# A change to a kernel

A Trainium2 kernel in raw Bass. Each change is traced through the code before it is run; then its result is given, and at the end why.

## The kernel

This version passes the check below. Parts that the changes do not touch are left out, as marked.

~~~python
from contextlib import ExitStack
import concourse.bass as bass
from concourse import mybir
F32 = mybir.dt.float32
BF16 = mybir.dt.bfloat16
ALU = mybir.AluOpType
ACT = mybir.ActivationFunctionType
AX = mybir.AxisListType
P = 128
B, L, D = 4, 1024, 256
NH, HD = 16, 16
S = 77
HID = 1024
KD = D // P
TT = L // P
HALF = 512
HT = HID // P
NG = 4
GH = NH // NG
PARTS = 3
Q_PART = [0, 0, 0, 1, 1, 2]
K_PART = [0, 1, 2, 0, 1, 0]
STACK = len(Q_PART) * HD
LN_EPS, Z_EPS = 1e-5, 1e-5
W_BLK = 16
CB = L // W_BLK
T = S + W_BLK - 1
BIG = 1e30
N_STAGE = 10
DC = D + 1
def attention_steps():
    return [(g, qc, kt) for g in range(NG) for qc in range(L // HALF) for kt in range((qc + 1) * HALF // P)]
def norm_units(kind, b):
    return ([("stats", kind, b, i) for i in range(4)] + [("variance", kind, b), ("rstd", kind, b)]
            + [("normal", kind, b, i) for i in range(4)])
def make_plan():
    ns = len(attention_steps())
    pace = 38
    front = lambda b: norm_units("x", b) + [("turn_x", b, i) for i in range(4)] + [("qk", b, i) for i in range(8)]
    back = lambda b: norm_units("student", b) + [("turn_s", b, i) for i in range(4)] + [("dist", b, i) for i in range(2)]
    values = lambda b: [("value", b, i) for i in range(TT // 2)]
    plan = [("context", b) for b in range(B)] + [("w_exp", i) for i in range(4)]
    plan += front(0) + values(0) + [("scores", 0, 0)]
    for b in range(B):
        fill = (back(b - 1) if b else []) + (front(b + 1) if b + 1 < B else [])
        done = 0
        for n in range(ns):
            if n + 1 < ns:
                plan.append(("scores", b, n + 1))
            plan.append(("products", b, n))
            upto = min(len(fill), max(0, (n - 1) * pace // (ns - 4)))
            plan += fill[done:upto]
            done = max(done, upto)
        assert done == len(fill)
        if b + 1 < B:
            plan += values(b + 1) + [("scores", b + 1, 0)]
        plan += [("wo", b, i) for i in range(TT // 2)]
    plan += back(B - 1)
    plan += [("w1", i) for i in range(4)] + [("warp",)]
    def ready(b):
        return ([("along", b, i) for i in range(TT // 2)] + norm_units("ffn", b)
                + [("turn_f", b, i) for i in range(4)])
    plan += ready(0)
    for b in range(B):
        plan += [("hidden", b, 0, m) for m in range(HT)]
        more = ready(b + 1) if b + 1 < B else []
        for m in range(HT):
            plan.append(("hidden", b, 1, m))
            plan += more[m * len(more) // HT:(m + 1) * len(more) // HT]
        plan += [("out", b, i) for i in range(TT // 2)]
    return plan
ITEM_KINDS = ("context", "w_exp", "turn_x", "qk", "value", "wo", "turn_s", "dist", "w1", "along", "turn_f", "out")
def layer(nc, x, ctx_in, Wq, Wk, Wv, Wo, W_exp, b_exp, up_w, up_b, down_w, W_con, b_con, down_b, out):
    steps = attention_steps()
    NS = len(steps)
    diag = [n for n, (g, qc, kt) in enumerate(steps) if kt * P >= qc * HALF]
    last_of = [n for n, (g, qc, kt) in enumerate(steps) if (kt + 1) * P == (qc + 1) * HALF]
    NO = len(last_of)
    def span(n):
        g, qc, kt = steps[n]
        q0 = max(qc * HALF, kt * P)
        return q0, (qc + 1) * HALF - q0
    plan = make_plan()
    item_of = {u: k for k, u in enumerate(u for u in plan if u[0] in ITEM_KINDS)}
    norm_of = {u[1:3]: k for k, u in enumerate(u for u in plan if u[0] == "variance")}
    def made(*unit):
        return item_of[unit] + 1
    def bank(*unit):
        return item_of[unit] % 2
    qk_dram = nc.dram_tensor("qk_parts", (B, 2, PARTS, D, L), BF16, kind="Internal").ap()
    dist_dram = nc.dram_tensor("dist", (B, S, L), F32, kind="Internal").ap()
    path_dram = nc.dram_tensor("path", (B, S, L), F32, kind="Internal").ap()
    mix_dram = nc.dram_tensor("mix", (HID, DC), F32, kind="Internal").ap()
    with ExitStack() as ctx:
        def sb(name, shape, dt=F32):
            return ctx.enter_context(nc.sbuf_tensor(name, shape, dt))
        def sem(name):
            return ctx.enter_context(nc.semaphore(name))
        X = sb("X", [P, B, TT, D])
        CTX = sb("CTX", [S, B, D])
        CTXT = sb("CTXT", [P, B, KD, S])
        AA = sb("AA", [S, B])
        IDENT = sb("IDENT", [P, P])
        ONES = sb("ONES", [P, S])
        MASK = sb("MASK", [P, P])
        WQKV = sb("WQKV", [P, KD, 3 * D])
        WOP = sb("WOP", [P, 2, D])
        BIAS = sb("BIAS", [P, D])
        BIAS2 = sb("BIAS2", [P, D])
        UPB = sb("UPB", [P, HT])
        BEFF = sb("BEFF", [P, HT])
        BEXP = sb("BEXP", [P, 8])
        ZT = sb("ZT", [P, HALF // 32])
        MIXA = sb("MIXA", [P, 8, DC])
        MIXT = sb("MIXT", [P, 4, DC])
        W1R = sb("W1R", [P, 8, DC])
        W2E = sb("W2E", [P, HT, DC])
        COEF = sb("COEF", [P, 2 * N_STAGE, 4, 4])
        STATS = sb("STATS", [P, TT, 6])
        MV = sb("MV", [P, TT, 2])
        VE = sb("VE", [P, TT])
        SD = sb("SD", [P, TT])
        RS = sb("RS", [P, TT])
        CORNER = sb("CORNER", [P, 1])
        START = sb("START", [P, 1])
        MIN2 = sb("MIN2", [P, CB])
        MOVE = sb("MOVE", [P, CB + 1])
        ENTER = sb("ENTER", [P, CB])
        XN = sb("XN", [P, TT, D])
        XNT = sb("XNT", [P, KD, L])
        ARENA = sb("ARENA", [P, ARENA_WORDS])
        at = [0]
        def view(words, dt=F32):
            a = ARENA[:, at[0]:at[0] + words]
            at[0] += words
            assert at[0] <= ARENA_WORDS, at[0]
            return a if dt == F32 else a.bitcast(dt)
        QP = view(2 * 2 * PARTS * L // 2, BF16).rearrange("p (m s c t) -> p m s c t", m=2, s=2, c=PARTS)
        at[0] = 0
        SNT = view(KD * L).rearrange("p (k t) -> p k t", k=KD)
        SQT = view(KD * L).rearrange("p (k t) -> p k t", k=KD)
        DSQ = view(L)
        DN = view(L)
        QST = view(2 * GH * L // 2, BF16).rearrange("p (u j t) -> p u j t", u=2, j=GH)
        KST = view(2 * GH * L // 2, BF16).rearrange("p (u j t) -> p u j t", u=2, j=GH)
        V1 = view(TT * NH * 32).rearrange("p (t h e) -> p t h e", t=TT, h=NH)
        A = view(2 * GH * HALF).rearrange("p (u j q) -> p u j q", u=2, j=GH)
        ONT = view(2 * L).rearrange("p (g t) -> p g t", g=2)
        TR = view(HALF).rearrange("p (t e) -> p t e", e=32)
        TB = view(2 * HALF).rearrange("p (q t e) -> p q t e", q=2, e=32)
        R1 = view(HALF)
        WE = A
        at[0] = 0
        DSK = view(T * CB).rearrange("p (t c) -> p t c", t=T)
        at[0] = 0
        PATH = view((T + 1) * (CB + 1)).rearrange("p (t c) -> p t c", t=T + 1)
        RSK = view((T + 1) * (CB + 1)).rearrange("p (t c) -> p t c", t=T + 1)
        LEFT_BACK = view(T * (CB + 1)).rearrange("p (t c) -> p t c", t=T)
        LEFT = LEFT_BACK[:, ::-1, ::-1]
        CODE_BACK = view((T + 1) * (CB + 1)).rearrange("p (t c) -> p t c", t=T + 1)
        CODE = CODE_BACK[:, ::-1]
        M2 = DSK
        UPM = CODE[:, 0:T, 0:CB]
        at[0] = 0
        HGE = view(2 * HT * HALF).rearrange("p (u m t) -> p u m t", u=2, m=HT)
        OUTB = view(2 * 2 * D).rearrange("p (u t d) -> p u t d", u=2, t=2)
        XFT = [XNT, view(KD * L).rearrange("p (k t) -> p k t", k=KD)]
        XB = view(TT * D).rearrange("p (t d) -> p t d", t=TT)
        PT = view(B * L)[0:S].rearrange("p (b t) -> p b t", b=B)
        W1E = MIXA.rearrange("p r d -> p (r d)")[:, 0:KD * HID].rearrange("p (k h) -> p k h", k=KD)
        psS = ctx.enter_context(nc.psum_tensor("psS", [P, 2, 2, HALF], F32))
        psO = ctx.enter_context(nc.psum_tensor("psO", [P, 2, HALF], F32))
        psW = ctx.enter_context(nc.psum_tensor("psW", [P, 2, HALF], F32))
        s_const = sem("s_const")
# ... lines 175 to 180 left out
        s_ready = sem("s_ready")
# ... lines 182 to 198 left out
        s_dist_out = sem("s_dist_out")
        s_dsk0 = sem("s_dsk0")
        s_dsk_in = sem("s_dsk_in")
        s_pre = sem("s_pre")
        s_row = sem("s_row")
        s_move = sem("s_move")
        s_enter = sem("s_enter")
        s_mark = sem("s_mark")
        s_path_out = sem("s_path_out")
        s_pt_in = sem("s_pt_in")
# ... lines 209 to 213 left out
        LAYOUT = {"A": (P, 1), "C": (16, 8), "D": (2, 64), "B": (1, P)}
        UP = [("A", [0, 1, 2]), ("C", [3, 4, 5]), ("D", [6, 7, 8]), ("B", [9])]
        DOWN = [(name, list(reversed(stages))) for name, stages in reversed(UP)]
        LOWBIT = {"A": 0, "C": 3, "D": 6, "B": 7}
        def pieces(name, dram, n):
            hi, lo = LAYOUT[name]
            if lo == 1:
                return [(0, P, dram.rearrange("(p r) c -> p r c", r=n))]
            v = dram.rearrange("(h r l) c -> h l r c", h=hi, r=n)
            return [(h * lo, lo, v[h]) for h in range(hi)]
        block = ctx.enter_context(nc.Block())
        @block.sync
        def _(sp):
# ... lines 227 to 238 left out
            def parts_out(b, m):
                for i in range(2):
                    sp.wait_ge(s_split, b * 8 + 4 * m + 2 * i + 2)
                    dst = qk_dram[b, i].rearrange("c (m p) t -> m p c t", m=2)[m]
                    sp.dma_start(dst, QP[:, m, i]).then_inc(s_parts_out, 16)
                sp.wait_ge(s_parts_out, b * 64 + 32 * (m + 1))
            def stack_in(b, g):
                if b * NG + g >= 2:
                    sp.wait_ge(s_qk, (b * NG + g - 1) * 2 * NS // NG)
                for slot in range(len(Q_PART)):
                    rows = slice(slot * HD, (slot + 1) * HD)
                    for i, (dst, part) in enumerate(((QST, Q_PART), (KST, K_PART))):
                        src = qk_dram[b, i, part[slot]].rearrange("(g j d) t -> g d j t", g=NG, j=GH)[g]
                        sp.dma_start(dst[rows, g % 2], src).then_inc(s_stack[g % 2], 16)
            def dist_out(b):
                sp.wait_ge(s_dn, b * 2 + 2)
                sp.dma_start(dist_dram[b], DN[0:S]).then_inc(s_dist_out, 16)
# ... lines 256 to 259 left out
            for b in range(B):
                stack_in(b, 2)
                if b:
# ... lines 263 to 269 left out
            sp.wait_ge(s_dsk0, 1)
            sp.wait_ge(s_dist_out, 16 * B)
            dist_v = dist_dram.rearrange("b i (w c) -> w b i c", w=W_BLK)
            for w in range(W_BLK):
                sp.dma_start(DSK[w:w + 97:32, w:w + S], dist_v[w]).then_inc(s_dsk_in, 16)
            sp.wait_ge(s_mark, T + 1)
            path_v = path_dram.rearrange("b i (w c) -> w b i c", w=W_BLK)
            for w in range(W_BLK):
                sp.dma_start(path_v[w], PATH[w:w + 97:32, w:w + S, 0:CB]).then_inc(s_path_out, 16)
            sp.wait_ge(s_path_out, 16 * W_BLK)
            sp.dma_start(PT, path_dram.rearrange("b i t -> i b t")).then_inc(s_pt_in, 16)
# ... lines 281 to 287 left out
        def _(pool):
            n_const = [0]
            def const(ins):
                ins.then_inc(s_const, 1)
                n_const[0] += 1
# ... lines 293 to 296 left out
            const(pool.memset(CORNER[:], BIG))
# ... lines 298 to 312 left out
            def load(dst, src):
                pool.dma_start(dst, src).then_inc(s_mix_dma, 16)
                n_dma[0] += 16
            def loaded():
                pool.wait_ge(s_mix_dma, n_dma[0])
            def mixed():
                pool.wait_ge(s_mix, n_mix[0])
            def mix(ins):
                ins.then_inc(s_mix, 1)
                n_mix[0] += 1
            for u, (plan, w) in enumerate(((UP, up_w), (DOWN, down_w))):
                for name, stages in plan:
# ... lines 325 to 343 left out
                        def halves(t):
                            return t[:, :, 0:width].rearrange("p (a x c) d -> p x a c d", x=2, c=c_n)
# ... lines 346 to 373 left out
        @block.scalar
        def _(act):
            for u in plan:
                kind = u[0]
                if kind == "variance":
                    act.wait_ge(s_var, norm_of[u[1:]] + 1)
                    nc.scalar.activation(SD[:], VE[:], ACT.Sqrt).then_inc(s_sd, 1)
                elif kind == "qk":
                    _, b, i = u
                    m, s, h = i // 4, (i // 2) % 2, i % 2
                    if i == 0 and b >= 2:
                        act.wait_ge(s_dist_out, 16 * (b - 1))
                    act.wait_ge(s_ready, made(*u))
                    nc.scalar.activation(QP[:, m, s, 0, h * HALF:(h + 1) * HALF], psW[:, bank(*u)], ACT.Copy,
                                         scale=0.25 if s == 0 else 1.0).then_inc(s_part1, 1)
                elif kind == "scores":
                    _, b, n = u
                    q0, N = span(n)
                    G = b * NS + n
                    for a in range(2):
                        act.wait_ge(s_qk, 2 * G + a + 1)
                        if G >= 2 and a == 0:
                            act.wait_ge(s_av, G - 1)
                        nc.scalar.activation(A[:, G % 2, 2 * a:2 * a + 2, 0:N], psS[:, a, :, 0:N],
                                             ACT.Square).then_inc(s_sq, 1)
                elif kind == "turn_s":
                    _, b, i = u
                    h, k = i // 2, i % 2
                    act.wait_ge(s_free, made(*u))
                    nc.scalar.activation(SQT[:, k, h * HALF:(h + 1) * HALF], SNT[:, k, h * HALF:(h + 1) * HALF],
                                         ACT.Square).then_inc(s_sqt, 1)
                elif kind == "dist":
                    _, b, h = u
                    act.wait_ge(s_free, made(*u))
                    nc.scalar.activation(DN[0:S, h * HALF:(h + 1) * HALF], DSQ[0:S, h * HALF:(h + 1) * HALF],
                                         ACT.Sqrt).then_inc(s_dn, 1)
                elif kind == "hidden":
                    _, b, h, m = u
                    n = h * HT + m
                    if m == 0 and b:
                        act.wait_ge(s_ready, made("out", b - 1, 2 * h + 1))
                    act.wait_ge(s_hid, b * 2 * HT + n + 1)
                    nc.scalar.activation(HGE[:, h, m], psS[:, (n % 4) // 2, n % 2], ACT.Gelu,
                                         bias=BEFF[:, m:m + 1]).then_inc(s_gelu, 1)
        @block.vector
        def _(dve):
            n_vec = [0]
            def vec(ins):
                ins.then_inc(s_vec, 1)
                n_vec[0] += 1
            def settled():
                dve.wait_ge(s_vec, n_vec[0])
# ... lines 426 to 433 left out
            def mask(b, n):
                dve.wait_ge(s_sq, 2 * (b * NS + n) + 2)
                blk = A[:, (b * NS + n) % 2, :, 0:P]
                nc.vector.tensor_tensor(out=blk, in0=blk, in1=MASK[:].unsqueeze(1).to_broadcast([P, GH, P]),
                                        op=ALU.mult).then_inc(s_mask, 1)
            def heads_out(b, n):
                g, qc, kt = steps[n]
                o = b * NO + last_of.index(n)
                dve.wait_ge(s_av, b * NS + n + 1)
                nc.vector.transpose(TR.rearrange("p t e -> p (t e)"), psO[:, o % 2]).then_inc(s_o_read, 1)
                dve.wait_ge(s_o_read, o + 1)
                vec(nc.vector.tensor_scalar(ZT[:], TR[:, :, HD], Z_EPS, None, ALU.add))
                settled()
                vec(nc.vector.reciprocal(ZT[:], ZT[:]))
                settled()
                vec(nc.vector.tensor_tensor(out=TB[:, qc, :, HD * (g % 2):HD * (g % 2 + 1)], in0=TR[:, :, 0:HD],
                                            in1=ZT[:].unsqueeze(2).to_broadcast([P, HALF // 32, HD]), op=ALU.mult))
                settled()
                if g % 2:
                    nc.vector.transpose(ONT[:, g // 2, qc * HALF:(qc + 1) * HALF],
                                        TB[:, qc].rearrange("p t e -> p (t e)")).then_inc(s_ont, 1)
            def forward():
                for t in range(T):
                    dve.wait_ge(s_row, t + 1)
                    above, row = RSK[:, t], RSK[:, t + 1]
                    nc.vector.tensor_tensor(out=MIN2[:], in0=above[:, 1:CB + 1], in1=above[:, 0:CB], op=ALU.min).then_inc(s_pre, 1)
                    nc.vector.stream_shuffle(row[:, 0:1], above[:, CB:CB + 1], FROM_LEFT).then_inc(s_pre, 1)
                    dve.wait_ge(s_pre, 2 * t + 2)
                    nc.vector.tensor_tensor_scan(row[:, 1:CB + 1], MIN2[:], DSK[:, t], row[:, 0:1],
                                                 ALU.min, ALU.add).then_inc(s_row, 1)
                dve.wait_ge(s_row, T + 1)
            def moves():
                up, dg = RSK[:, 0:T, 1:CB + 1], RSK[:, 0:T, 0:CB]
                vec(nc.vector.tensor_tensor(out=M2, in0=up, in1=dg, op=ALU.min))
                vec(nc.vector.tensor_tensor(out=UPM, in0=up, in1=dg, op=ALU.is_lt))
                vec(nc.vector.memset(CODE[:, T], 1.0))
                vec(nc.vector.memset(CODE[:, 0:T, CB], 0.0))
                vec(nc.vector.memset(LEFT[:, :, CB], 0.0))
                settled()
                vec(nc.vector.tensor_scalar(UPM, UPM, -2.0, 1.0, ALU.mult, ALU.add))
                vec(nc.vector.tensor_tensor(out=LEFT[:, :, 0:CB], in0=M2, in1=RSK[:, 1:T + 1, 0:CB], op=ALU.is_gt))
                settled()
                vec(nc.vector.scalar_tensor_tensor(out=CODE[:, 0:T, 0:CB], in0=LEFT[:, :, 0:CB], scalar=0.0, in1=UPM,
                                                   op0=ALU.is_equal, op1=ALU.mult))
                vec(nc.vector.memset(PATH[:, T], 0.0))
                settled()
                nc.vector.tensor_copy(PATH[:, T, CB:CB + 1], START[:]).then_inc(s_mark, 1)
                vec(nc.vector.stream_shuffle(LEFT[:, 0:T - 1, CB], LEFT[:, 1:T, 0], FROM_RIGHT))
                vec(nc.vector.stream_shuffle(CODE[:, 0:T - 1, CB], CODE[:, 1:T, 0], FROM_RIGHT))
                settled()
            def backward():
                for s in range(T):
                    t = T - 1 - s
                    below, row = PATH[:, t + 1], PATH[:, t]
                    dve.wait_ge(s_mark, s + 1)
                    nc.vector.tensor_tensor(out=MOVE[:], in0=below, in1=CODE[:, t + 1], op=ALU.mult).then_inc(s_move, 1)
                    nc.vector.stream_shuffle(row[:, CB:CB + 1], below[:, 0:1], FROM_RIGHT).then_inc(s_enter, 1)
                    dve.wait_ge(s_move, s + 1)
                    nc.vector.scalar_tensor_tensor(out=ENTER[:], in0=MOVE[:, 0:CB], scalar=-1.0, in1=MOVE[:, 1:CB + 1],
                                                   op0=ALU.is_equal, op1=ALU.max).then_inc(s_enter, 1)
                    dve.wait_ge(s_enter, 2 * s + 2)
                    nc.vector.tensor_tensor_scan(row[:, 0:CB][:, ::-1], LEFT_BACK[:, s, 0:CB], ENTER[:, ::-1],
                                                 row[:, CB:CB + 1], ALU.mult, ALU.add).then_inc(s_mark, 1)
            for u in plan:
# ... lines 498 to 529 left out
                elif kind == "normal":
                    _, what, b, i = u
                    for t in (2 * i, 2 * i + 1):
                        ins = nc.vector.tensor_scalar(XN[:, t], X[:, b, t], MV[:, t, 0:1], RS[:, t:t + 1],
                                                      ALU.subtract, ALU.mult)
                    ins.then_inc(s_xn, 1)
                elif kind in ("turn_x", "turn_s", "turn_f"):
# ... lines 537 to 540 left out
                    dst = {"turn_x": XNT, "turn_s": SNT, "turn_f": XFT[b % 2]}[kind]
# ... lines 542 to 574 left out
                elif kind == "dist":
                    _, b, h = u
                    nc.vector.tensor_scalar(DSQ[0:S, h * HALF:(h + 1) * HALF], got[0:S], AA[:, b:b + 1], 0.0,
                                            ALU.add, ALU.max).then_inc(s_free, 1)
                    if u == ("dist", B - 1, 1):
                        dve.wait_ge(s_dist_out, 16 * B)
                        nc.vector.memset(DSK, 0.0).then_inc(s_dsk0, 1)
                        vec(nc.vector.memset(RSK[:, 0], BIG))
                        settled()
                        nc.vector.tensor_copy(RSK[:, 0, 0:1], CORNER[:]).then_inc(s_row, 1)
# ... lines 585 to 587 left out
                elif kind == "warp":
                    vec(nc.vector.tensor_tensor(out=BEFF[:], in0=UPB[:], in1=W1R[:, :, D], op=ALU.add))
                    dve.wait_ge(s_dsk_in, 16 * W_BLK)
                    forward()
                    moves()
                    backward()
# ... lines 594 to 606 left out
        def _(pe):
# ... lines 608 to 611 left out
            def scores(b, n):
                g, qc, kt = steps[n]
                q0, N = span(n)
                G = b * NS + n
# ... lines 616 to 624 left out
            def products(b, n):
                g, qc, kt = steps[n]
                q0, N = span(n)
                G = b * NS + n
# ... lines 629 to 641 left out
            for u in plan:
                kind = u[0]
                if kind in ITEM_KINDS:
                    if item_of[u] >= 2:
                        pe.wait_ge(s_free, item_of[u] - 1)
                    W = psW[:, bank(*u)]
# ... lines 648 to 657 left out
                elif kind in ("turn_x", "turn_s", "turn_f"):
# ... lines 659 to 662 left out
                    for t in range(4):
                        ins = nc.tensor.transpose(W[:, t * P:(t + 1) * P], XN[:, 4 * h + t, k * P:(k + 1) * P], IDENT[:])
# ... lines 665 to 693 left out
                elif kind == "dist":
# ... lines 695 to 697 left out
                    for k in range(KD):
# ... lines 699 to 709 left out
                elif kind == "along":
                    _, b, i = u
                    if b == 0 and i == 0:
                        pe.wait_ge(s_pt_in, 16)
                    for j in range(2):
                        t = 2 * i + j
                        ins = nc.tensor.matmul(W[:, j * D:(j + 1) * D], PT[:, b, t * P:(t + 1) * P], CTX[:, b],
# ... lines 717 to 739 left out
N_CONST = 5 + 2 + 2 * B
ARENA_WORDS = 27300
N_MIX = 1 + 2 * N_STAGE * 6
N_MIX_DMA = 16 * (2 * (3 * 1 + 3 * 16 + 3 * 2 + 1) + 1 + 2 * ((1 + 16) + (16 + 2) + (2 + 1)) + 1 + 2)
FROM_LEFT = [W_BLK] + list(range(W_BLK - 1)) + list(range(W_BLK, 32))
FROM_RIGHT = list(range(1, 32)) + [31]
_INS = ['x', 'ctx_1024', 'L0_attn_Wq', 'L0_attn_Wk', 'L0_attn_Wv', 'L0_attn_Wo', 'L0_ffn_W_exp', 'L0_ffn_b_exp',
        'L0_ffn_up_weights', 'L0_ffn_up_bias', 'L0_ffn_down_weights', 'L0_ffn_W_con', 'L0_ffn_b_con', 'L0_ffn_down_bias']
def kernel(**inputs):
# ... lines 749 to 753 left out
    for name in _INS:
        a = np.ascontiguousarray(inputs[name])
        arrays[f"in_{name}"] = a
        args.append(nc.dram_tensor(f"in_{name}", a.shape, mybir.dt.from_np(a.dtype), kind="ExternalInput").ap())
    args.append(nc.dram_tensor("out_0", (B, L, D), F32, kind="ExternalOutput").ap())
# ... lines 759 to 762 left out
~~~

## The check

Each version is built for the chip and then run in the instruction-level simulator with its race detector on. The run must end, and the outputs must be finite and agree with the reference within bounds. A version can fail by a data race, a semaphore race, a deadlock, NaN or inf, wrong values, a read of memory that it has not written, or a refusal by the build. The simulator fills memory that was never written with NaN and refuses most reads of bytes that still belong to an earlier tile.

## Change 1, to the kernel above

~~~diff
--- before.py
+++ after.py
@@ -28,47 +28,51 @@
 BIG = 1e30
 N_STAGE = 10
 DC = D + 1
+PASS = [slice(0, 96), slice(96, 128)]
+CH, GRP, RING = 23, 4, 8
+CP = CB + 2
 def attention_steps():
     return [(g, qc, kt) for g in range(NG) for qc in range(L // HALF) for kt in range((qc + 1) * HALF // P)]
 def norm_units(kind, b):
     return ([("stats", kind, b, i) for i in range(4)] + [("variance", kind, b), ("rstd", kind, b)]
             + [("normal", kind, b, i) for i in range(4)])
+def spread(parts, fill):
+    plan = []
+    for n, units in enumerate(parts):
+        plan += units + fill[n * len(fill) // len(parts):(n + 1) * len(fill) // len(parts)]
+    return plan
 def make_plan():
     ns = len(attention_steps())
-    pace = 38
     front = lambda b: norm_units("x", b) + [("turn_x", b, i) for i in range(4)] + [("qk", b, i) for i in range(8)]
     back = lambda b: norm_units("student", b) + [("turn_s", b, i) for i in range(4)] + [("dist", b, i) for i in range(2)]
     values = lambda b: [("value", b, i) for i in range(TT // 2)]
+    warp = lambda p: ([("warp_start", p)] + [("forward", p, t) for t in range(T)] + [("moves", p)]
+                      + [("backward", p, t) for t in reversed(range(T))])
+    ready = lambda b: ([("along", b, i) for i in range(TT // 2)] + norm_units("ffn", b)
+                       + [("turn_f", b, i) for i in range(4)])
     plan = [("context", b) for b in range(B)] + [("w_exp", i) for i in range(4)]
     plan += front(0) + values(0) + [("scores", 0, 0)]
     for b in range(B):
-        fill = (back(b - 1) if b else []) + (front(b + 1) if b + 1 < B else [])
-        done = 0
-        for n in range(ns):
-            if n + 1 < ns:
-                plan.append(("scores", b, n + 1))
-            plan.append(("products", b, n))
-            upto = min(len(fill), max(0, (n - 1) * pace // (ns - 4)))
-            plan += fill[done:upto]
-            done = max(done, upto)
-        assert done == len(fill)
+        steps = [([("scores", b, n + 1)] if n + 1 < ns else []) + [("products", b, n)] for n in range(ns)]
         if b + 1 < B:
-            plan += values(b + 1) + [("scores", b + 1, 0)]
-        plan += [("wo", b, i) for i in range(TT // 2)]
-    plan += back(B - 1)
-    plan += [("w1", i) for i in range(4)] + [("warp",)]
-    def ready(b):
-        return ([("along", b, i) for i in range(TT // 2)] + norm_units("ffn", b)
-                + [("turn_f", b, i) for i in range(4)])
+            plan += steps[0] + spread(steps[1:-3], (back(b - 1) if b else []) + front(b + 1))
+            plan += sum(steps[-3:], []) + values(b + 1) + [("scores", b + 1, 0)] + [("wo", b, i) for i in range(TT // 2)]
+        else:
+            plan += steps[0] + spread(steps[1:9], back(b - 1))
+            rest = steps[9:] + [[("wo", b, i)] for i in range(TT // 2)] + [[u] for u in back(b)]
+            rest.insert(4, [("w1", i) for i in range(4)] + [("bias",)])
+            plan += spread(rest, warp(0))
     plan += ready(0)
+    parts = []
     for b in range(B):
-        plan += [("hidden", b, 0, m) for m in range(HT)]
+        parts += [[("hidden", b, 0, m)] for m in range(HT)]
         more = ready(b + 1) if b + 1 < B else []
         for m in range(HT):
-            plan.append(("hidden", b, 1, m))
-            plan += more[m * len(more) // HT:(m + 1) * len(more) // HT]
-        plan += [("out", b, i) for i in range(TT // 2)]
-    return plan
+            parts.append([("hidden", b, 1, m)] + more[m * len(more) // HT:(m + 1) * len(more) // HT])
+            if (b, m) == (B - 2, 0):
+                warped = len(parts) - 1
+        parts += [[("out", b, i)] for i in range(TT // 2)]
+    return plan + spread(parts[:warped], warp(1)) + sum(parts[warped:], [])
 ITEM_KINDS = ("context", "w_exp", "turn_x", "qk", "value", "wo", "turn_s", "dist", "w1", "along", "turn_f", "out")
 def layer(nc, x, ctx_in, Wq, Wk, Wv, Wo, W_exp, b_exp, up_w, up_b, down_w, W_con, b_con, down_b, out):
     steps = attention_steps()
@@ -88,8 +92,12 @@
     def bank(*unit):
         return item_of[unit] % 2
     qk_dram = nc.dram_tensor("qk_parts", (B, 2, PARTS, D, L), BF16, kind="Internal").ap()
-    dist_dram = nc.dram_tensor("dist", (B, S, L), F32, kind="Internal").ap()
-    path_dram = nc.dram_tensor("path", (B, S, L), F32, kind="Internal").ap()
+    dist_dram = nc.dram_tensor("dist", (B, W_BLK * (T + 1) * CB), F32, kind="Internal").ap()
+    path_dram = nc.dram_tensor("path", (B, W_BLK * (T + 1) * CB), BF16, kind="Internal").ap()
+    def by_step(dram, b):
+        return dram[b, 0:W_BLK * T * CB].rearrange("(w t c) -> w t c", w=W_BLK, t=T)
+    def by_row(dram, b):
+        return dram[b].rearrange("(w t c) -> t w c", w=W_BLK, t=T + 1)[0:S]
     mix_dram = nc.dram_tensor("mix", (HID, DC), F32, kind="Internal").ap()
     with ExitStack() as ctx:
         def sb(name, shape, dt=F32):
@@ -123,11 +131,12 @@
         RS = sb("RS", [P, TT])
         CORNER = sb("CORNER", [P, 1])
         START = sb("START", [P, 1])
-        MIN2 = sb("MIN2", [P, CB])
-        MOVE = sb("MOVE", [P, CB + 1])
-        ENTER = sb("ENTER", [P, CB])
-        XN = sb("XN", [P, TT, D])
-        XNT = sb("XNT", [P, KD, L])
+        MOVE = sb("MOVE", [P, CB + 1], BF16)
+        ENTER = sb("ENTER", [P, CB], BF16)
+        FIRST = sb("FIRST", [P, CB + 1], BF16)
+        XX = sb("XX", [P, TT * D + KD * L])
+        XN = XX[:, 0:TT * D].rearrange("p (t d) -> p t d", t=TT)
+        XNT = XX[:, TT * D:TT * D + KD * L].rearrange("p (k t) -> p k t", k=KD)
         ARENA = sb("ARENA", [P, ARENA_WORDS])
         at = [0]
         def view(words, dt=F32):
@@ -135,12 +144,22 @@
             at[0] += words
             assert at[0] <= ARENA_WORDS, at[0]
             return a if dt == F32 else a.bitcast(dt)
+        def view_back():
+            return (view(KD * L).rearrange("p (k t) -> p k t", k=KD), view(KD * L).rearrange("p (k t) -> p k t", k=KD),
+                    view(L), view(L))
         QP = view(2 * 2 * PARTS * L // 2, BF16).rearrange("p (m s c t) -> p m s c t", m=2, s=2, c=PARTS)
         at[0] = 0
-        SNT = view(KD * L).rearrange("p (k t) -> p k t", k=KD)
-        SQT = view(KD * L).rearrange("p (k t) -> p k t", k=KD)
-        DSQ = view(L)
-        DN = view(L)
+        BACK = [view_back()] * (B - 1)
+        R1 = ARENA[:, at[0]:at[0] + HALF]
+        ROWS = view((RING + 1) * (CB + 1)).rearrange("p (t c) -> p t c", t=RING + 1)
+        MINS = view(RING * CB).rearrange("p (t c) -> p t c", t=RING)
+        UPM = view(GRP * CB // 2, BF16).rearrange("p (t c) -> p t c", t=GRP)
+        warp_end = at[0]
+        at[0] = 0
+        DSK = view(2 * CH * CB).rearrange("p (u t c) -> p u t c", u=2, t=CH)
+        CODE = view((T + 1) * CP // 2, BF16).rearrange("p (t c) -> p t c", t=T + 1)
+        LEFT0 = XX[:, 0:T * CP // 2].bitcast(BF16).rearrange("p (t c) -> p t c", t=T)
+        at[0] = warp_end
         QST = view(2 * GH * L // 2, BF16).rearrange("p (u j t) -> p u j t", u=2, j=GH)
         KST = view(2 * GH * L // 2, BF16).rearrange("p (u j t) -> p u j t", u=2, j=GH)
         V1 = view(TT * NH * 32).rearrange("p (t h e) -> p t h e", t=TT, h=NH)
@@ -148,25 +167,18 @@
         ONT = view(2 * L).rearrange("p (g t) -> p g t", g=2)
         TR = view(HALF).rearrange("p (t e) -> p t e", e=32)
         TB = view(2 * HALF).rearrange("p (q t e) -> p q t e", q=2, e=32)
-        R1 = view(HALF)
+        ZERO = TB.rearrange("p q t e -> p (q t e)")[:, 0:W_BLK * (T + 1) * CB // P]
         WE = A
-        at[0] = 0
-        DSK = view(T * CB).rearrange("p (t c) -> p t c", t=T)
-        at[0] = 0
-        PATH = view((T + 1) * (CB + 1)).rearrange("p (t c) -> p t c", t=T + 1)
-        RSK = view((T + 1) * (CB + 1)).rearrange("p (t c) -> p t c", t=T + 1)
-        LEFT_BACK = view(T * (CB + 1)).rearrange("p (t c) -> p t c", t=T)
-        LEFT = LEFT_BACK[:, ::-1, ::-1]
-        CODE_BACK = view((T + 1) * (CB + 1)).rearrange("p (t c) -> p t c", t=T + 1)
-        CODE = CODE_BACK[:, ::-1]
-        M2 = DSK
-        UPM = CODE[:, 0:T, 0:CB]
-        at[0] = 0
+        at[0] = warp_end
+        BACK = BACK + [view_back()]
+        XN_LAST = view(TT * D).rearrange("p (t d) -> p t d", t=TT)
+        at[0] = warp_end
+        LEFT = [LEFT0, view(T * CP // 2, BF16).rearrange("p (t c) -> p t c", t=T)]
         HGE = view(2 * HT * HALF).rearrange("p (u m t) -> p u m t", u=2, m=HT)
         OUTB = view(2 * 2 * D).rearrange("p (u t d) -> p u t d", u=2, t=2)
         XFT = [XNT, view(KD * L).rearrange("p (k t) -> p k t", k=KD)]
         XB = view(TT * D).rearrange("p (t d) -> p t d", t=TT)
-        PT = view(B * L)[0:S].rearrange("p (b t) -> p b t", b=B)
+        PT = view(3 * L)[0:S].rearrange("p (b t) -> p b t", b=3)
         W1E = MIXA.rearrange("p r d -> p (r d)")[:, 0:KD * HID].rearrange("p (k h) -> p k h", k=KD)
         psS = ctx.enter_context(nc.psum_tensor("psS", [P, 2, 2, HALF], F32))
         psO = ctx.enter_context(nc.psum_tensor("psO", [P, 2, HALF], F32))
@@ -197,7 +209,11 @@
         s_sqt = sem("s_sqt")
         s_dn = sem("s_dn")
         s_dist_out = sem("s_dist_out")
+        s_zero = sem("s_zero")
         s_dsk0 = sem("s_dsk0")
+        s_ring = sem("s_ring")
+        s_kind = sem("s_kind")
+        s_moves = sem("s_moves")
         s_dsk_in = sem("s_dsk_in")
         s_pre = sem("s_pre")
         s_row = sem("s_row")
@@ -252,14 +268,21 @@
                         sp.dma_start(dst[rows, g % 2], src).then_inc(s_stack[g % 2], 16)
             def dist_out(b):
                 sp.wait_ge(s_dn, b * 2 + 2)
-                sp.dma_start(dist_dram[b], DN[0:S]).then_inc(s_dist_out, 16)
+                if b == 0:
+                    sp.wait_ge(s_zero, 16 * B)
+                sp.dma_start(by_row(dist_dram, b), BACK[b][3][0:S].rearrange("p (w c) -> p w c", w=W_BLK)).then_inc(s_dist_out, 16)
+            sp.wait_ge(s_const, N_CONST)
+            for b in range(B):
+                sp.dma_start(dist_dram[b].rearrange("(p n) -> p n", p=P), ZERO).then_inc(s_zero, 16)
             parts_out(0, 0)
             stack_in(0, 0)
             stack_in(0, 1)
             parts_out(0, 1)
             for b in range(B):
+                if b == B - 1:
+                    dist_out(b - 1)
                 stack_in(b, 2)
-                if b:
+                if 0 < b < B - 1:
                     dist_out(b - 1)
                 stack_in(b, 3)
                 if b + 1 < B:
@@ -267,17 +290,6 @@
                         parts_out(b + 1, m)
                         stack_in(b + 1, m)
             dist_out(B - 1)
-            sp.wait_ge(s_dsk0, 1)
-            sp.wait_ge(s_dist_out, 16 * B)
-            dist_v = dist_dram.rearrange("b i (w c) -> w b i c", w=W_BLK)
-            for w in range(W_BLK):
-                sp.dma_start(DSK[w:w + 97:32, w:w + S], dist_v[w]).then_inc(s_dsk_in, 16)
-            sp.wait_ge(s_mark, T + 1)
-            path_v = path_dram.rearrange("b i (w c) -> w b i c", w=W_BLK)
-            for w in range(W_BLK):
-                sp.dma_start(path_v[w], PATH[w:w + 97:32, w:w + S, 0:CB]).then_inc(s_path_out, 16)
-            sp.wait_ge(s_path_out, 16 * W_BLK)
-            sp.dma_start(PT, path_dram.rearrange("b i t -> i b t")).then_inc(s_pt_in, 16)
             for b in range(B):
                 for i in range(TT // 2):
                     sp.wait_ge(s_free, made("out", b, i))
@@ -294,6 +306,7 @@
             const(pool.memset(MASK[:], 1.0))
             const(pool.memset(ONES[:], 1.0))
             const(pool.memset(START[:], 0.0))
+            const(pool.memset(ZERO, 0.0))
             const(pool.memset(CORNER[:], BIG))
             pool.wait_ge(s_const, n_const[0])
             const(pool.affine_select(out=IDENT[:], in_=IDENT[:], compare_op=ALU.not_equal, fill=1.0, base=0,
@@ -320,8 +333,8 @@
             def mix(ins):
                 ins.then_inc(s_mix, 1)
                 n_mix[0] += 1
-            for u, (plan, w) in enumerate(((UP, up_w), (DOWN, down_w))):
-                for name, stages in plan:
+            for u, (groups, w) in enumerate(((UP, up_w), (DOWN, down_w))):
+                for name, stages in groups:
                     for st in stages:
                         for p0, n, src in pieces(name, w[st].rearrange("q o i -> q (o i)"), 4):
                             load(COEF[p0:p0 + n, u * N_STAGE + st], src)
@@ -371,6 +384,50 @@
                 load(W2E[p0:p0 + n, :, 0:D], v)
             loaded()
             assert (n_mix[0], n_dma[0]) == (N_MIX, N_MIX_DMA), (n_mix, n_dma)
+            def distances(p, k):
+                for b in SEQS[p]:
+                    pool.dma_start(DSK[32 * b:32 * b + W_BLK, k % 2],
+                                   by_step(dist_dram, b)[:, k * CH:(k + 1) * CH]).then_inc(s_dsk_in, 16)
+            for u in plan:
+                if u[0] == "warp_start":
+                    p = u[1]
+                    pool.wait_ge(s_dist_out, 16 * (SEQS[p][-1] + 1))
+                    if p == 0:
+                        pool.memset(DSK, 0.0).then_inc(s_dsk0, 1)
+                        pool.wait_ge(s_dsk0, 1)
+                    for k in range(2):
+                        distances(p, k)
+                elif u[0] == "forward":
+                    _, p, t = u
+                    if t % GRP < GRP - 1:
+                        continue
+                    q, g = PASS[p], t // GRP
+                    r = t % RING - GRP + 1
+                    pool.wait_ge(s_row, p * (T + 1) + t + 2)
+                    if g and r == 0:
+                        pool.tensor_copy(ROWS[q, 0], ROWS[q, RING]).then_inc(s_ring, 1)
+                        pool.wait_ge(s_ring, p * N_WRAP + g * GRP // RING)
+                    up, dg = ROWS[q, r:r + GRP, 1:CB + 1], ROWS[q, r:r + GRP, 0:CB]
+                    lf = LEFT[p][q, t - GRP + 1:t + 1, 0:CB]
+                    pool.tensor_tensor(out=UPM[q], in0=up, in1=dg, op=ALU.is_lt).then_inc(s_kind, 1)
+                    pool.tensor_tensor(out=lf, in0=MINS[q, r:r + GRP], in1=ROWS[q, r + 1:r + GRP + 1, 1:CB + 1],
+                                       op=ALU.is_gt).then_inc(s_kind, 1)
+                    pool.wait_ge(s_kind, 2 * (p * (T // GRP) + g + 1))
+                    pool.scalar_tensor_tensor(out=CODE[q, t - GRP + 1:t + 1, 0:CB], in0=UPM[q], scalar=-2.0, in1=lf,
+                                              op0=ALU.mult, op1=ALU.subtract).then_inc(s_moves, 1)
+                    k = (t + 1) // CH + 1
+                    if (t + 1) // CH > (t + 1 - GRP) // CH and 2 <= k < T // CH:
+                        distances(p, k)
+                elif u[0] == "backward" and u[2] == 0:
+                    p = u[1]
+                    pool.wait_ge(s_mark, (p + 1) * (T + 1))
+                    for b in SEQS[p]:
+                        pool.dma_start(by_step(path_dram, b), CODE[32 * b:32 * b + W_BLK, 1:T + 1, 0:CB]).then_inc(s_path_out, 16)
+                    pool.wait_ge(s_path_out, 16 * (SEQS[p][-1] + 1))
+                    for b in SEQS[p]:
+                        if b >= 3:
+                            pool.wait_ge(s_ready, made("along", b - 3, TT // 2 - 1))
+                        pool.dma_start(PT[:, b % 3].rearrange("p (w c) -> p w c", w=W_BLK), by_row(path_dram, b)).then_inc(s_pt_in, 16)
         @block.scalar
         def _(act):
             for u in plan:
@@ -400,16 +457,20 @@
                     _, b, i = u
                     h, k = i // 2, i % 2
                     act.wait_ge(s_free, made(*u))
+                    SNT, SQT = BACK[b][0:2]
                     nc.scalar.activation(SQT[:, k, h * HALF:(h + 1) * HALF], SNT[:, k, h * HALF:(h + 1) * HALF],
                                          ACT.Square).then_inc(s_sqt, 1)
                 elif kind == "dist":
                     _, b, h = u
                     act.wait_ge(s_free, made(*u))
+                    DSQ, DN = BACK[b][2:4]
                     nc.scalar.activation(DN[0:S, h * HALF:(h + 1) * HALF], DSQ[0:S, h * HALF:(h + 1) * HALF],
                                          ACT.Sqrt).then_inc(s_dn, 1)
                 elif kind == "hidden":
                     _, b, h, m = u
                     n = h * HT + m
+                    if m == 0 and b == 0:
+                        act.wait_ge(s_dist_out, 16 * B)
                     if m == 0 and b:
                         act.wait_ge(s_ready, made("out", b - 1, 2 * h + 1))
                     act.wait_ge(s_hid, b * 2 * HT + n + 1)
@@ -439,6 +500,8 @@
             def heads_out(b, n):
                 g, qc, kt = steps[n]
                 o = b * NO + last_of.index(n)
+                if (b, n) == (0, last_of[0]):
+                    dve.wait_ge(s_zero, 16 * B)
                 dve.wait_ge(s_av, b * NS + n + 1)
                 nc.vector.transpose(TR.rearrange("p t e -> p (t e)"), psO[:, o % 2]).then_inc(s_o_read, 1)
                 dve.wait_ge(s_o_read, o + 1)
@@ -452,48 +515,50 @@
                 if g % 2:
                     nc.vector.transpose(ONT[:, g // 2, qc * HALF:(qc + 1) * HALF],
                                         TB[:, qc].rearrange("p t e -> p (t e)")).then_inc(s_ont, 1)
-            def forward():
-                for t in range(T):
-                    dve.wait_ge(s_row, t + 1)
-                    above, row = RSK[:, t], RSK[:, t + 1]
-                    nc.vector.tensor_tensor(out=MIN2[:], in0=above[:, 1:CB + 1], in1=above[:, 0:CB], op=ALU.min).then_inc(s_pre, 1)
-                    nc.vector.stream_shuffle(row[:, 0:1], above[:, CB:CB + 1], FROM_LEFT).then_inc(s_pre, 1)
-                    dve.wait_ge(s_pre, 2 * t + 2)
-                    nc.vector.tensor_tensor_scan(row[:, 1:CB + 1], MIN2[:], DSK[:, t], row[:, 0:1],
-                                                 ALU.min, ALU.add).then_inc(s_row, 1)
-                dve.wait_ge(s_row, T + 1)
-            def moves():
-                up, dg = RSK[:, 0:T, 1:CB + 1], RSK[:, 0:T, 0:CB]
-                vec(nc.vector.tensor_tensor(out=M2, in0=up, in1=dg, op=ALU.min))
-                vec(nc.vector.tensor_tensor(out=UPM, in0=up, in1=dg, op=ALU.is_lt))
-                vec(nc.vector.memset(CODE[:, T], 1.0))
-                vec(nc.vector.memset(CODE[:, 0:T, CB], 0.0))
-                vec(nc.vector.memset(LEFT[:, :, CB], 0.0))
+            def warp_start(p):
+                q = PASS[p]
+                vec(nc.vector.memset(ROWS[q, 0], BIG))
+                vec(nc.vector.memset(FIRST[q], 0.0))
                 settled()
-                vec(nc.vector.tensor_scalar(UPM, UPM, -2.0, 1.0, ALU.mult, ALU.add))
-                vec(nc.vector.tensor_tensor(out=LEFT[:, :, 0:CB], in0=M2, in1=RSK[:, 1:T + 1, 0:CB], op=ALU.is_gt))
+                vec(nc.vector.tensor_copy(FIRST[q, CB:CB + 1], START[q]))
+                nc.vector.tensor_copy(ROWS[q, 0, 0:1], CORNER[q]).then_inc(s_row, 1)
+            def forward(p, t):
+                q, n = PASS[p], p * T + t
+                above = ROWS[q, (t - 1) % RING + 1 if t else 0]
+                row, least = ROWS[q, t % RING + 1], MINS[q, t % RING]
+                if t % CH == 0:
+                    dve.wait_ge(s_dsk_in, 16 * sum(len(SEQS[i]) * (t // CH + 1 if i == p else T // CH) for i in range(p + 1)))
+                if t % GRP == 0 and t >= RING:
+                    dve.wait_ge(s_moves, p * (T // GRP) + (t - RING) // GRP + 1)
+                dve.wait_ge(s_row, p * (T + 1) + t + 1)
+                nc.vector.tensor_tensor(out=least, in0=above[:, 1:CB + 1], in1=above[:, 0:CB], op=ALU.min).then_inc(s_pre, 1)
+                nc.vector.stream_shuffle(row[:, 0:1], above[:, CB:CB + 1], FROM_LEFT).then_inc(s_pre, 1)
+                dve.wait_ge(s_pre, 2 * n + 2)
+                nc.vector.tensor_tensor_scan(row[:, 1:CB + 1], least, DSK[q, t // CH % 2, t % CH], row[:, 0:1],
+                                             ALU.min, ALU.add).then_inc(s_row, 1)
+            def moves(p):
+                q = PASS[p]
+                dve.wait_ge(s_moves, (p + 1) * (T // GRP))
+                vec(nc.vector.memset(CODE[q, T], 0.0))
+                vec(nc.vector.memset(CODE[q, T - 1, CB:CB + 1], 0.0))
+                vec(nc.vector.memset(LEFT[p][q, T - 1, CB:CB + 1], 0.0))
+                vec(nc.vector.stream_shuffle(LEFT[p][q, 0:T - 1, CB], LEFT[p][q, 1:T, 0], FROM_RIGHT))
+                vec(nc.vector.stream_shuffle(CODE[q, 0:T - 1, CB], CODE[q, 1:T, 0], FROM_RIGHT))
                 settled()
-                vec(nc.vector.scalar_tensor_tensor(out=CODE[:, 0:T, 0:CB], in0=LEFT[:, :, 0:CB], scalar=0.0, in1=UPM,
-                                                   op0=ALU.is_equal, op1=ALU.mult))
-                vec(nc.vector.memset(PATH[:, T], 0.0))
-                settled()
-                nc.vector.tensor_copy(PATH[:, T, CB:CB + 1], START[:]).then_inc(s_mark, 1)
-                vec(nc.vector.stream_shuffle(LEFT[:, 0:T - 1, CB], LEFT[:, 1:T, 0], FROM_RIGHT))
-                vec(nc.vector.stream_shuffle(CODE[:, 0:T - 1, CB], CODE[:, 1:T, 0], FROM_RIGHT))
-                settled()
-            def backward():
-                for s in range(T):
-                    t = T - 1 - s
-                    below, row = PATH[:, t + 1], PATH[:, t]
-                    dve.wait_ge(s_mark, s + 1)
-                    nc.vector.tensor_tensor(out=MOVE[:], in0=below, in1=CODE[:, t + 1], op=ALU.mult).then_inc(s_move, 1)
-                    nc.vector.stream_shuffle(row[:, CB:CB + 1], below[:, 0:1], FROM_RIGHT).then_inc(s_enter, 1)
-                    dve.wait_ge(s_move, s + 1)
-                    nc.vector.scalar_tensor_tensor(out=ENTER[:], in0=MOVE[:, 0:CB], scalar=-1.0, in1=MOVE[:, 1:CB + 1],
-                                                   op0=ALU.is_equal, op1=ALU.max).then_inc(s_enter, 1)
-                    dve.wait_ge(s_enter, 2 * s + 2)
-                    nc.vector.tensor_tensor_scan(row[:, 0:CB][:, ::-1], LEFT_BACK[:, s, 0:CB], ENTER[:, ::-1],
-                                                 row[:, CB:CB + 1], ALU.mult, ALU.add).then_inc(s_mark, 1)
+                nc.vector.tensor_copy(ENTER[q, 0:1], START[q]).then_inc(s_mark, 1)
+            def backward(p, t):
+                q, n = PASS[p], p * T + T - 1 - t
+                below, row = CODE[q, t + 2] if t + 1 < T else FIRST[q], CODE[q, t + 1]
+                dve.wait_ge(s_mark, n + p + 1)
+                nc.vector.scalar_tensor_tensor(out=MOVE[q], in0=row[:, 0:CB + 1], scalar=1.0, in1=below[:, 0:CB + 1],
+                                               op0=ALU.add, op1=ALU.mult).then_inc(s_move, 1)
+                dve.wait_ge(s_move, n + 1)
+                nc.vector.scalar_tensor_tensor(out=ENTER[q], in0=MOVE[q, 0:CB], scalar=-1.0, in1=MOVE[q, 1:CB + 1],
+                                               op0=ALU.is_equal, op1=ALU.max).then_inc(s_enter, 1)
+                nc.vector.stream_shuffle(row[:, CB:CB + 1], below[:, 0:1], FROM_RIGHT).then_inc(s_enter, 1)
+                dve.wait_ge(s_enter, 2 * n + 2)
+                nc.vector.tensor_tensor_scan(row[:, 0:CB][:, ::-1], LEFT[p][q, t, 1:CB + 1][:, ::-1], ENTER[q, ::-1],
+                                             row[:, CB:CB + 1], ALU.mult, ALU.add).then_inc(s_mark, 1)
             for u in plan:
                 kind = u[0]
                 if kind in ITEM_KINDS and kind != "qk":
@@ -530,7 +595,8 @@
                 elif kind == "normal":
                     _, what, b, i = u
                     for t in (2 * i, 2 * i + 1):
-                        ins = nc.vector.tensor_scalar(XN[:, t], X[:, b, t], MV[:, t, 0:1], RS[:, t:t + 1],
+                        dst = XN_LAST if (what, b) == ("student", B - 1) else XN
+                        ins = nc.vector.tensor_scalar(dst[:, t], X[:, b, t], MV[:, t, 0:1], RS[:, t:t + 1],
                                                       ALU.subtract, ALU.mult)
                     ins.then_inc(s_xn, 1)
                 elif kind in ("turn_x", "turn_s", "turn_f"):
@@ -538,7 +604,7 @@
                     h, k = i // 2, i % 2
                     if kind == "turn_s" and i == 0 and b + 1 < B:
                         dve.wait_ge(s_parts_out, 64 * (b + 2))
-                    dst = {"turn_x": XNT, "turn_s": SNT, "turn_f": XFT[b % 2]}[kind]
+                    dst = {"turn_x": XNT, "turn_s": BACK[b][0], "turn_f": XFT[b % 2]}[kind]
                     nc.vector.tensor_copy(dst[:, k, h * HALF:(h + 1) * HALF], got).then_inc(s_free, 1)
                 elif kind == "qk":
                     _, b, i = u
@@ -574,23 +640,22 @@
                                             op=ALU.add).then_inc(s_free, 1)
                 elif kind == "dist":
                     _, b, h = u
+                    DSQ = BACK[b][2]
                     nc.vector.tensor_scalar(DSQ[0:S, h * HALF:(h + 1) * HALF], got[0:S], AA[:, b:b + 1], 0.0,
                                             ALU.add, ALU.max).then_inc(s_free, 1)
-                    if u == ("dist", B - 1, 1):
-                        dve.wait_ge(s_dist_out, 16 * B)
-                        nc.vector.memset(DSK, 0.0).then_inc(s_dsk0, 1)
-                        vec(nc.vector.memset(RSK[:, 0], BIG))
-                        settled()
-                        nc.vector.tensor_copy(RSK[:, 0, 0:1], CORNER[:]).then_inc(s_row, 1)
                 elif kind == "w1":
                     h, k = u[1] // 2, u[1] % 2
                     nc.vector.tensor_copy(W1E[:, k, h * HALF:(h + 1) * HALF], got).then_inc(s_free, 1)
-                elif kind == "warp":
+                elif kind == "bias":
                     vec(nc.vector.tensor_tensor(out=BEFF[:], in0=UPB[:], in1=W1R[:, :, D], op=ALU.add))
-                    dve.wait_ge(s_dsk_in, 16 * W_BLK)
-                    forward()
-                    moves()
-                    backward()
+                elif kind == "warp_start":
+                    warp_start(u[1])
+                elif kind == "forward":
+                    forward(*u[1:])
+                elif kind == "moves":
+                    moves(u[1])
+                elif kind == "backward":
+                    backward(*u[1:])
                 elif kind == "out":
                     _, b, i = u
                     if i == 0:
@@ -660,8 +725,9 @@
                     h, k = i // 2, i % 2
                     what = {"turn_x": "x", "turn_s": "student", "turn_f": "ffn"}[kind]
                     pe.wait_ge(s_xn, 4 * norm_of[what, b] + 2 * h + 2)
+                    src = XN_LAST if (what, b) == ("student", B - 1) else XN
                     for t in range(4):
-                        ins = nc.tensor.transpose(W[:, t * P:(t + 1) * P], XN[:, 4 * h + t, k * P:(k + 1) * P], IDENT[:])
+                        ins = nc.tensor.transpose(W[:, t * P:(t + 1) * P], src[:, 4 * h + t, k * P:(k + 1) * P], IDENT[:])
                 elif kind == "qk":
                     _, b, i = u
                     m, s, h = i // 4, (i // 2) % 2, i % 2
@@ -695,6 +761,7 @@
                     _, b, h = u
                     cols = slice(h * HALF, (h + 1) * HALF)
                     pe.wait_ge(s_free, made("turn_s", b, 2 * h + 1))
+                    SNT, SQT = BACK[b][0:2]
                     for k in range(KD):
                         nc.tensor.matmul(W[0:S], CTXT[:, b, k], SNT[:, k, cols], start=k == 0, stop=False)
                     pe.wait_ge(s_sqt, b * 4 + 2 * h + 2)
@@ -709,11 +776,11 @@
                         ins = nc.tensor.transpose(W[:, r * P:(r + 1) * P], W1R[:, 4 * h + r, k * P:(k + 1) * P], IDENT[:])
                 elif kind == "along":
                     _, b, i = u
-                    if b == 0 and i == 0:
-                        pe.wait_ge(s_pt_in, 16)
+                    if i == 0:
+                        pe.wait_ge(s_pt_in, 16 * SEQS_UNTIL[b])
                     for j in range(2):
                         t = 2 * i + j
-                        ins = nc.tensor.matmul(W[:, j * D:(j + 1) * D], PT[:, b, t * P:(t + 1) * P], CTX[:, b],
+                        ins = nc.tensor.matmul(W[:, j * D:(j + 1) * D], PT[:, b % 3, t * P:(t + 1) * P], CTX[:, b],
                                                start=True, stop=True)
                 elif kind == "hidden":
                     _, b, h, m = u
@@ -737,8 +804,11 @@
                                                    start=m == 0, stop=m == HT - 1)
                 if kind in ITEM_KINDS:
                     ins.then_inc(s_ready, 1)
-N_CONST = 5 + 2 + 2 * B
-ARENA_WORDS = 27300
+N_CONST = 6 + 2 + 2 * B
+ARENA_WORDS = 27430
+SEQS = [[0, 1, 2], [3]]
+SEQS_UNTIL = [3, 3, 3, 4]
+N_WRAP = (T // GRP - 1) * GRP // RING
 N_MIX = 1 + 2 * N_STAGE * 6
 N_MIX_DMA = 16 * (2 * (3 * 1 + 3 * 16 + 3 * 2 + 1) + 1 + 2 * ((1 + 16) + (16 + 2) + (2 + 1)) + 1 + 2)
 FROM_LEFT = [W_BLK] + list(range(W_BLK - 1)) + list(range(W_BLK, 32))
~~~

### Trace

1. The hunks in order.
 - Constants: `PASS` (partitions 0-96, 96-128), `CH, GRP, RING = 23, 4, 8`, `CP = 66`.
 - Plan: per-step warp units in two passes, spread among other work.
 - DRAM: `dist_dram` and `path_dram` skewed, path in BF16.
 - SBUF: `XX` holds XN and XNT. `ROWS` has 9 rows, `MINS` 8, `UPM` 4. `DSK` has two chunks; `CODE`, `LEFT0`, `BACK`, `XN_LAST`, `ZERO` and a three-slot `PT` are re-laid.
 - Semaphores: `s_zero`, `s_ring`, `s_kind`, `s_moves`.
 - sync: zero fill, skewed dist_out, warp DMAs removed.
 - gpsimd: chunk loads, group classification, path out and PT in.
 - scalar: `BACK[b]`, one extra wait before the first hidden.
 - vector: the ring `forward`, `moves`, `backward` in BF16.
 - PE: `XN_LAST`, waits on `s_pt_in`.
 - Tail constants: `N_CONST`, `ARENA_WORDS`, `SEQS`, `N_WRAP`.

2. Space. T = 77+16-1 = 92. BACK takes 6144 words; ROWS 585, MINS 512 and UPM 128 give warp_end = 7369. Attention: QST, KST, V1 and A at 4096 each reach 23753, ONT 25801, TR 26313, TB 27337, within 27430. FFN: LEFT[1] 3036, HGE 8192, OUTB 1024, XFT 2048, XB 2048, PT 3072 reach 26789. DSK 2944 plus CODE 3069 = 6013, under 6144, so they stop short of ROWS. The named tensors add to about 51999 words, or 207996 bytes, against about 208 KiB usable. It fits.

3. DRAM skew. `by_row` puts (i, w) at w*93*64 + i*64. `by_step` reads w*92*64 + t*64, and with t = w+i the two agree. ZERO is 16*93*64/128 = 744 words, inside TB's 1024. Vector first writes TB in `heads_out`, behind `dve.wait_ge(s_zero, 16 * B)`, and the first dist_out also waits for `s_zero`. The corners are therefore written zeros.

4. Chunk loading. Chunks 0 and 1 load at warp_start. Chunk 2 reuses slot 0 when (t+1)//23 rises, at t = 23, after the pool waited `s_row >= 25`, so steps 0..22 have finished reading slot 0. Chunk 3 is issued at t = 47, after steps through 47, so slot 1 (23..45) is free. DVE waits 48*(k+1) for pass 0; pass 1 adds 16*(k+1) to 192. Could a later chunk's increments meet an earlier wait? Chunks 0 and 1 are both in flight on one semaphore: t = 0 waits 48 while six DMAs can add up to 96. The Trainium skill's DMA page warns that two DMAs in flight sharing one semaphore can pass such a wait early. That is a second suspicion: after `distances(p, 0)` and `distances(p, 1)` nothing separates the increments, and `s_dsk_in >= 48` may be reached with parts of chunk 0 missing. It is real unless other DVE work delays it, which is no ordering.

5. Wrap counts. Groups end at t = 3, 7, 11, ..., 91. r = t%8-3 is 0 or 4. Copies happen at g = 2, 4, ..., 22, waiting 1..11; N_WRAP = 22*4//8 = 11. `s_kind` waits 2*(g+1) in pass 0, last 46, and continues from 46 in pass 1. The counts agree.

6. What the ring wait protects. Row t is written to `ROWS[q, t % RING + 1]`: t = 3 to 4, t = 7 to 8, t = 11 to 4, t = 15 to 8. DVE waits only at group starts: `dve.wait_ge(s_moves, p * (T // GRP) + (t - RING) // GRP + 1)`. At t = 8 it asks for 1 (group 0 finished), at t = 12 for 2, at t = 88 for 21. So while writing group g+1, only groups through g-1 are known done.

7. Does group g read a row that group g+1 overwrites? Group 1 (t = 7, r = 4) reads `up, dg = ROWS[q, 4:8, ...]` after `s_row >= 9`. Its first row, ROWS[4], is step 3's output. DVE step 11 writes ROWS[4] again, by the shuffle into column 0 and the scan into columns 1..64. Between that read and that write stands only `s_moves >= 1`, from group 0. Step 11's other waits are `s_row >= 12` and `s_pre`, both raised by DVE itself. Chunk waits occur only at t = 0, 23, 46, 69. Nothing orders the pool's `is_lt` read before DVE's write.

8. Even groups. Group 2 (t = 11, r = 0) runs `pool.tensor_copy(ROWS[q, 0], ROWS[q, RING])` after `s_row >= 13`. ROWS[8] holds step 7. Step 15 rewrites ROWS[8], having waited at t = 12 for `s_moves >= 2`, groups 0 and 1 only. `s_ring` is waited for only by the pool. The same hole repeats at the end: group 21 reads ROWS[4] and step 91 (slot 91%8+1 = 4) writes it, with 21 groups finished required at t = 88.

9. Could the interleaved units close it? In pass 0 DVE also handles masks, heads_out, wo and back units, waiting on PE and scalar semaphores. The printed waits of those engines in these units lead back to no `s_moves`, `s_kind` or `s_ring`; bodies of scores and products are partly left out, and the verdict does not use them. In pass 1, the hidden units give the vector queue no printed pool-dependent wait. MINS[4..7] and ROWS[5..8], by contrast, are covered by the wait at t = 12; of ROWS and MINS, only the row just above a group is exposed.

10. Remaining places. LEFT0 overlies XN and XNT, whose last attention uses precede warp_start in DVE order through `s_ready`; the last student norm goes to XN_LAST. XN_LAST and BACK[3] fill QST and KST exactly, written after wo(3). `moves` waits for all groups before the shuffles. `backward`: MOVE reads the whole old row, including CB; the shuffle to row column CB follows `s_move`, so it is ordered. CODE holds -2*up - left and the +1 restores the sign code. PT slot 0 reuse for b = 3 waits for along(0, 3). The BF16 to F32 load into PT is a casting DMA issued from gpsimd, which the Trainium skill's DMA page allows there. These close.

11. Weighing. The read of the row above each group, in steps 7 and 8, is unordered against the vector engine's rewrite on every group from g = 1; it needs no unusual plan. The shared `s_dsk_in` is a semaphore weakness beside it, met earlier in time but less certain to be counted, since its DMAs are on one queue. No build refusal or deadlock appears in the printed lines. Values may still be right if the pool keeps up, yet a detector of unordered accesses should report the ROWS pair. The forecast is a data race.

Verdict before the run: it fails with a data race (chance of passing: 24 in 100).

### Result

The version was refused by the build.

~~~text
AssertionError: tensor_tensor on nc.gpsimd: is_lt with in0 dt.float32, in1 dt.float32 and out dt.bfloat16 has no Pool-engine datapath: with a floating-point out the Pool engine runs only pow, or add, subtract and mult on floating-point inputs (neuron-cc: NCC_IBIR766 "the Pool engine only supports pow/add/subtract/mult for float TensorTensor", or NCC_IXCG966 / NCC_IXCG083 when in0 is a 32- or 64-bit integer); use nc.vector.tensor_tensor
  line 829, in kernel: layer(nc, *args)
  line 299, in layer: @block.gpsimd
  line 412, in _: pool.tensor_tensor(out=UPM[q], in0=up, in1=dg, op=ALU.is_lt).then_inc(s_kind, 1)
~~~

## Trying a fix

The build refuses `pool.tensor_tensor(out=UPM[q], ..., op=ALU.is_lt)`: F32 inputs and BF16 out, but with a floating-point output the Pool engine runs only pow, add, subtract and mult. The change put this classification on gpsimd; the next line, `op=ALU.is_gt` into the BF16 `lf`, is the same slip. The repair moves both compares to vector. The ring copy and the small combine move with them: left on Pool, the ring copy would need handshakes around `ROWS[q, 0]`. A wait for every earlier group then also closes trace steps 7 and 8. Trace step 4 shows another hole: six DMAs may raise `s_dsk_in` while 48 is awaited, so chunk 1 must wait for chunk 0. Ring, BF16 codes, spread plan and Pool DMAs stay.

~~~diff
--- before.py
+++ after.py
@@ -396,24 +396,12 @@
                         pool.memset(DSK, 0.0).then_inc(s_dsk0, 1)
                         pool.wait_ge(s_dsk0, 1)
-                    for k in range(2):
-                        distances(p, k)
+                    distances(p, 0)
+                    pool.wait_ge(s_dsk_in, 16 * (p * (T // CH) * len(SEQS[0]) + len(SEQS[p])))
+                    distances(p, 1)
                 elif u[0] == "forward":
                     _, p, t = u
                     if t % GRP < GRP - 1:
                         continue
-                    q, g = PASS[p], t // GRP
-                    r = t % RING - GRP + 1
                     pool.wait_ge(s_row, p * (T + 1) + t + 2)
-                    if g and r == 0:
-                        pool.tensor_copy(ROWS[q, 0], ROWS[q, RING]).then_inc(s_ring, 1)
-                        pool.wait_ge(s_ring, p * N_WRAP + g * GRP // RING)
-                    up, dg = ROWS[q, r:r + GRP, 1:CB + 1], ROWS[q, r:r + GRP, 0:CB]
-                    lf = LEFT[p][q, t - GRP + 1:t + 1, 0:CB]
-                    pool.tensor_tensor(out=UPM[q], in0=up, in1=dg, op=ALU.is_lt).then_inc(s_kind, 1)
-                    pool.tensor_tensor(out=lf, in0=MINS[q, r:r + GRP], in1=ROWS[q, r + 1:r + GRP + 1, 1:CB + 1],
-                                       op=ALU.is_gt).then_inc(s_kind, 1)
-                    pool.wait_ge(s_kind, 2 * (p * (T // GRP) + g + 1))
-                    pool.scalar_tensor_tensor(out=CODE[q, t - GRP + 1:t + 1, 0:CB], in0=UPM[q], scalar=-2.0, in1=lf,
-                                              op0=ALU.mult, op1=ALU.subtract).then_inc(s_moves, 1)
                     k = (t + 1) // CH + 1
                     if (t + 1) // CH > (t + 1 - GRP) // CH and 2 <= k < T // CH:
@@ -529,6 +517,6 @@
                 if t % CH == 0:
                     dve.wait_ge(s_dsk_in, 16 * sum(len(SEQS[i]) * (t // CH + 1 if i == p else T // CH) for i in range(p + 1)))
-                if t % GRP == 0 and t >= RING:
-                    dve.wait_ge(s_moves, p * (T // GRP) + (t - RING) // GRP + 1)
+                if t % GRP == 0 and t:
+                    dve.wait_ge(s_moves, p * (T // GRP) + t // GRP)
                 dve.wait_ge(s_row, p * (T + 1) + t + 1)
                 nc.vector.tensor_tensor(out=least, in0=above[:, 1:CB + 1], in1=above[:, 0:CB], op=ALU.min).then_inc(s_pre, 1)
@@ -537,4 +525,18 @@
                 nc.vector.tensor_tensor_scan(row[:, 1:CB + 1], least, DSK[q, t // CH % 2, t % CH], row[:, 0:1],
                                              ALU.min, ALU.add).then_inc(s_row, 1)
+                if t % GRP == GRP - 1:
+                    g, r = t // GRP, t % RING - GRP + 1
+                    dve.wait_ge(s_row, p * (T + 1) + t + 2)
+                    if g and r == 0:
+                        nc.vector.tensor_copy(ROWS[q, 0], ROWS[q, RING]).then_inc(s_ring, 1)
+                        dve.wait_ge(s_ring, p * N_WRAP + g * GRP // RING)
+                    up, dg = ROWS[q, r:r + GRP, 1:CB + 1], ROWS[q, r:r + GRP, 0:CB]
+                    lf = LEFT[p][q, t - GRP + 1:t + 1, 0:CB]
+                    nc.vector.tensor_tensor(out=UPM[q], in0=up, in1=dg, op=ALU.is_lt).then_inc(s_kind, 1)
+                    nc.vector.tensor_tensor(out=lf, in0=MINS[q, r:r + GRP], in1=ROWS[q, r + 1:r + GRP + 1, 1:CB + 1],
+                                            op=ALU.is_gt).then_inc(s_kind, 1)
+                    dve.wait_ge(s_kind, 2 * (p * (T // GRP) + g + 1))
+                    nc.vector.scalar_tensor_tensor(out=CODE[q, t - GRP + 1:t + 1, 0:CB], in0=UPM[q], scalar=-2.0, in1=lf,
+                                                   op0=ALU.mult, op1=ALU.subtract).then_inc(s_moves, 1)
             def moves(p):
                 q = PASS[p]
~~~

Vector already runs these compares in the version that passes. Each group raises `s_kind` twice and `s_moves` once, so the last counts are 46 and 23 in pass 0. Vector then waits only on its own earlier increments there, and Pool still frees chunk slots by `s_row`. Pool waits for 48 and 208 between the first chunks, equal to the counts vector needs. Remaining risk lies in the overlays and BF16 path code, which no run has reached yet. Chance of passing: 66 in 100.

The patched version gave wrong values.

~~~text
output 0 (4, 1024, 256): relative error 4.003e-01 (under 2e-2 is asked for); farthest at (0, 1015, 249): -1.7298393249511719 for 4.598049163818359
~~~

### A second try, on top of the first

The refusal is gone, and neither a race nor a deadlock is reported; a fault that the refusal hid now shows: output 0 has relative error 4.003e-01 against the asked 2e-2. The change's left test compares `MINS` with `ROWS[q, r + 1:r + GRP + 1, 1:CB + 1]`, and the first try carried it over. Row `t % RING + 1` keeps the left neighbour of cell c at column c and the cell itself at column c + 1. The original `moves` compared `M2` with `RSK[:, 1:T + 1, 0:CB]`, the left neighbour. The new line compares with the cell, which already includes its own distance, so wrong moves enter `LEFT` and `CODE` and `backward` marks a wrong path. Columns `0:CB` are needed; the `up` and `dg` slices are already right.

~~~diff
--- before.py
+++ after.py
@@ -534,5 +534,5 @@
                     lf = LEFT[p][q, t - GRP + 1:t + 1, 0:CB]
                     nc.vector.tensor_tensor(out=UPM[q], in0=up, in1=dg, op=ALU.is_lt).then_inc(s_kind, 1)
-                    nc.vector.tensor_tensor(out=lf, in0=MINS[q, r:r + GRP], in1=ROWS[q, r + 1:r + GRP + 1, 1:CB + 1],
+                    nc.vector.tensor_tensor(out=lf, in0=MINS[q, r:r + GRP], in1=ROWS[q, r + 1:r + GRP + 1, 0:CB],
                                             op=ALU.is_gt).then_inc(s_kind, 1)
                     dve.wait_ge(s_kind, 2 * (p * (T // GRP) + g + 1))
~~~

With columns `0:CB`, `LEFT` again holds min(up, diagonal) > left. `CODE + 1` then gives 1, -1 and 0 as before, or -2 where up and left are both set, which `ENTER` turns into 0. The shuffled column CB, the reversed scan and the skewed path addresses agree with the original when retraced. Column 0 was written by the shuffle before the scan and is covered by the same waits, so no count or space changes. A second value fault in a left-out part remains possible. Chance of passing: 92 in 100.

The patched version passed the check.

The run confirms the `0:CB` repair: that line alone turned wrong values into a pass. The patched version was not run on a chip. The patch cures both faults but gives up Pool's classification and the overlap of the first two chunk loads. The chunk wait was not tested alone; "must wait" is too strong, since one semaphore per slot would serve. "Vector already runs these compares" is false for `is_gt`, which read `0:CB`.

## Why change 1 failed

In `tensor_tensor` the Pool engine has no datapath for a comparison of floating-point inputs with a floating-point output. The rule comes from the message. Before the change both comparisons were issued with `nc.vector.tensor_tensor`, and that choice of engine protected them.

The second rule comes from the recurrence in the code: a left move is decided by the lesser of up and diagonal against the left neighbour, so both sides must be values from before the cell's own distance is added. The old `in1=RSK[:, 1:T + 1, 0:CB]` kept that rule.

On a chip. The build refuses this version, so no program exists and nothing reaches a chip.

The trace in hindsight. No step asked whether the compute instructions moved to gpsimd are legal there; step 10 checked only the casting DMA. Step 5 counted `s_kind` and step 7 named "the pool's `is_lt` read", both taking the comparison as buildable; step 11 then said that no build refusal appears. The diff shows both the removed `nc.vector` comparison and the new `pool.tensor_tensor(... op=ALU.is_lt)`.

No step compared the slices of the two `is_gt` lines either, though the diff shows the removed `0:CB` and the new `1:CB + 1`. The first try carried that line over, and its run gave wrong values. Step 11 said that values may still be right if the pool keeps up; the wrong slice does not depend on timing, so that was false too.

The ROWS race of steps 7 and 8 follows from the printed waits; no run tested it, since the failing version was never built. The patched version puts reader and writer on one queue, and vector waits for both comparisons of a group through `s_kind` before it goes on to the next step. The shared `s_dsk_in` of step 4 is real as a rule of the DMA page, and one queue does not remove it, as step 11 suggests: a DMA's packets may be spread over engines, and nothing is ordered across engines. In the patched version Pool waits for chunk 0 before it issues chunk 1.

Step 11 called the race unordered "on every group from g = 1", which is one group too many. The row above group g is rewritten at step 4g + 7, so groups 1 to 21 are exposed, while for group 22 that would be step 95 and the last step is 91.

To carry over. When a change moves elementwise work to gpsimd, check each operation against the input and output dtypes that the Pool engine accepts before tracing its semaphores; in `tensor_tensor` a float comparison such as `is_lt` or `is_gt` with a floating-point output is refused. Then compare each moved operand's slice with the old one, since a refusal hides wrong values.
